# Relational graph convolution with highway output, products by seven-block Winograd scheme

A Trainium2 kernel in Tile, and a series of changes to it. Each change is traced through the code, then its result is given.

The kernel normalises each block of `x`, applies a ReLU, and stores the rows in `h_dram` and transposed operands in `h_op`. Each `step` multiplies one pair of blocks by one weight matrix with seven half-size block products on PE, drained from PSUM by ACT and DVE, while the next matrix is loaded and combined in `wbuf` between the products. Beside the first steps, the generator `index` ranks the edges by matmul counts, scatters them into `table`, and sorts the nodes of each of three relation groups by edge count. Beside the later steps, `edges` gathers rows of `y` slot by slot through GpSimd and accumulates them into `u`, with an `If` block for nodes that have more edges than planned. The last product forms the part of the gate that comes from `u`; Tile supplies the semaphores and slots, and the Python interleaving sets the written order.

## The inputs

The reference program's inputs, by name, type and shape:

~~~text
x: float32 [1250, 1024]
src: int32 [20000]
dst: int32 [20000]
edge_type_8: int32 [20000]
L0_gnn_weight: float32 [8, 1024, 1024]
L0_gnn_root: float32 [1024, 1024]
L0_gnn_bias: float32 [1024]
L0_gnn_w_gate: float32 [2048, 1024]
L0_gnn_b_gate: float32 [1024]
~~~

## The kernel

This version passes the check below.

~~~python
from contextlib import ExitStack
from itertools import zip_longest
import concourse.bass as bass
import concourse.tile as tile
from concourse import mybir
from concourse.masks import make_identity
from concourse._compat import with_exitstack
F32 = mybir.dt.float32
BF16 = mybir.dt.bfloat16
I32 = mybir.dt.int32
AF = mybir.ActivationFunctionType
OP = mybir.AluOpType
AX = mybir.AxisListType
EPS = 1e-5
@with_exitstack
def tile_rgcn_highway(
    ctx: ExitStack,
    tc: tile.TileContext,
    x: bass.AP,
    src: bass.AP,
    dst: bass.AP,
    etype: bass.AP,
    weight: bass.AP,
    root: bass.AP,
    bias: bass.AP,
    w_gate: bass.AP,
    b_gate: bass.AP,
    out: bass.AP,
):
    nc = tc.nc
    P = 128
    N, D = x.shape
    R = weight.shape[0]
    E = src.shape[0]
    KC = D // P
    KQ = KC // 2
    Q = D // 2
    ND = -(-N // P)
    NP = ND // 2
    NCH = -(-E // P)
    EL = E - (NCH - 1) * P
    G = 3
    R0 = (0, 3, 6, R)
    K = ((20, 10, 8, 7, 7, 6, 5, 5, 4, 3), (20, 10, 8, 7, 7, 6, 5, 5, 4, 3),
         (16, 7, 6, 5, 4, 4, 3, 3, 2, 2))
    SLOTS = max(max(k) for k in K)
    WIDE = SLOTS + R
    MORE = 4
    KEYS = ND * P
    NHI = G * ND
    NTB = R * ND
    FAR = 1 << 20
    CG = 4
    A11, A12, A22, S1, S2, S3, S4 = range(7)
    A21 = S3
    def nrows(d):
        return min(P, N - d * P)
    def block(d):
        return slice(d * P, d * P + nrows(d))
    def nedges(c):
        return P if c < NCH - 1 else EL
    const = ctx.enter_context(tc.tile_pool(name="const", bufs=1))
    keep = ctx.enter_context(tc.tile_pool(name="keep", bufs=1))
    wpool = ctx.enter_context(tc.tile_pool(name="wpool", bufs=1))
    rows = ctx.enter_context(tc.tile_pool(name="rows", bufs=4))
    dram = ctx.enter_context(tc.tile_pool(name="dram", bufs=1, space=bass.MemoryType.DRAM))
    psum = ctx.enter_context(tc.tile_pool(name="psum", bufs=1, space=bass.MemoryType.PSUM))
    h_dram = dram.tile([N, D], F32, name="h_dram")
    u_dram = dram.tile([N, D], F32, name="u_dram")
    hr_dram = dram.tile([N, D], F32, name="hr_dram")
    z_dram = dram.tile([N, D], F32, name="z_dram")
    keys_dram = dram.tile([NCH * P], I32, name="keys_dram")
    los_dram = dram.tile([NCH * P], I32, name="los_dram")
    y = [dram.tile([(R0[g + 1] - R0[g]) * N, D], F32, name=f"y{g}") for g in range(G)]
    table = dram.tile([G * KEYS * WIDE, 1], I32, name="table")
    table_more = dram.tile([G * KEYS * MORE, 1], I32, name="table_more")
    val_dram = dram.tile([G, KEYS], F32, name="val_dram")
    node_dram = [dram.tile([KEYS, 1], I32, name=f"node_dram{g}") for g in range(G)]
    def bank():
        return psum.tile([P, 512], F32, name="ps", bufs=6)
    wbuf = [wpool.tile([P, KQ, Q], F32, name=f"w{i}") for i in range(9)]
    class Factors:
        def __init__(self, w, old=None):
            self.w, self.old = w, old
        def load(self, i, j, to):
            queue = nc.scalar if self.old else nc.sync
            queue.dma_start(to, self.w[i * Q:(i + 1) * Q, j * Q:(j + 1) * Q]
                            .rearrange("(k p) n -> p k n", p=P))
            return to
        def load_first(self):
            old = self.old
            if old is None:
                free = wbuf
                self.place = dict(b11=free[0], t3=free[1], b22=free[2], t1=free[3], t2=free[4],
                                  b21=free[5], t4=free[6])
                self.spare = free[7:]
            else:
                p = old.place
                self.place = dict(b11=old.spare[0], t3=old.spare[1], b22=p["b11"], t1=p["t1"],
                                  t2=p["t2"], b21=p["b22"], t4=p["t3"])
                self.spare = [p["b21"], p["t4"]]
            p = self.place
            self.of = {A11: p["b11"], A12: p["b21"], S4: p["b22"], S1: p["t1"], S2: p["t2"],
                       S3: p["t3"], A22: p["t4"]}
            self.load(0, 0, p["b11"])
            self.load(0, 1, p["t3"])
        def load_b22(self):
            self.load(1, 1, self.place["b22"])
        def load_b21(self):
            self.load(1, 0, self.place["b21"])
        def make_t1(self):
            p = self.place
            nc.vector.tensor_sub(p["t1"], p["t3"], p["b11"])
        def make_t2_t3(self):
            p = self.place
            nc.vector.tensor_sub(p["t2"], p["b22"], p["t1"])
            nc.vector.tensor_sub(p["t3"], p["b22"], p["t3"])
        def make_t4(self):
            p = self.place
            nc.vector.tensor_sub(p["t4"], p["b21"], p["t2"])
    def transposed(aop, part, of, n):
        for half, to in enumerate(((A11, A12), (A21, A22))[part]):
            p = bank().rearrange("p (k f) -> p k f", k=KQ)
            for i in range(KQ):
                k = KQ * half + i
                nc.tensor.transpose(p[:, i, :n], of[:n, k * P:(k + 1) * P], ident[:n, :n])
            copy = nc.vector.tensor_copy if half else nc.scalar.copy
            copy(aop[:, to, :, :n], p[:, :, :n])
            if n < P:
                nc.gpsimd.memset(aop[:, to, :, n:], 0.0)
    def left(aop):
        nc.vector.tensor_add(aop[:, S1], aop[:, A21], aop[:, A22])
        nc.vector.tensor_sub(aop[:, S2], aop[:, S1], aop[:, A11])
        nc.vector.tensor_sub(aop[:, S3], aop[:, A11], aop[:, A21])
        nc.vector.tensor_sub(aop[:, S4], aop[:, A12], aop[:, S2])
    def product(aop, w, to, between=lambda j: None):
        c11, c12 = to[0][:, :Q], to[0][:, Q:]
        c21, c22 = to[1][:, :Q], to[1][:, Q:]
        step = [0]
        def add(b, i, fresh=False):
            for k in range(KQ):
                nc.tensor.matmul(b, aop[:, i, k, :], w.of[i][:, k, :], start=(fresh and k == 0),
                                 stop=(k == KQ - 1), skip_group_check=True)
        def done():
            between(step[0])
            step[0] += 1
        b, c = bank(), bank()
        add(b, A11, True)
        nc.scalar.copy(c11, b)
        done()
        add(c, S1, True)
        nc.scalar.copy(c22, c)
        done()
        add(b, S2)
        nc.scalar.copy(c12, b)
        done()
        add(c, S4)
        nc.vector.tensor_add(c12, c12, c)
        done()
        add(b, S3)
        d = rows.tile([P, Q], F32, name="part", bufs=2)
        nc.scalar.copy(d, b)
        nc.vector.tensor_add(c22, c22, d)
        done()
        a = bank()
        add(a, A12, True)
        nc.vector.tensor_add(c11, c11, a)
        done()
        add(b, A22)
        nc.scalar.copy(c21, b)
        done()
    mats = [weight[0], root] + [weight[r] for r in range(1, R)] + [w_gate[D:, :], w_gate[:D, :]]
    ROOT = 1
    NM = len(mats)
    fac = []
    for w in mats:
        fac.append(Factors(w, fac[-1] if fac else None))
    def step(s, i, between=lambda j: None):
        def beside(j):
            new = fac[s + 1]
            if i == 0 and j == 2 and s > 0:
                fac[s].make_t4()
            if i == 0 and j == 3:
                new.load_first()
            if i == NP - 1:
                if j == 0:
                    new.load_b22()
                elif j == 1:
                    new.make_t1()
                elif j == 3:
                    new.load_b21()
                elif j == 5:
                    new.make_t2_t3()
            between(j)
        t = [rows.tile([P, D], F32, name="row") for _ in range(2)]
        product(h_op[i], fac[s], t, between=beside)
        for part in range(2):
            d = i + part * NP
            n = nrows(d)
            at = slice(d * P, d * P + n)
            if s == NM - 2:
                to = z_dram[at, :]
            elif s == ROOT:
                to = hr_dram[at, :]
            else:
                r = s - (s > ROOT)
                g = max(k for k in range(G) if R0[k] <= r)
                o = (r - R0[g]) * N + d * P
                to = y[g][o:o + n, :]
            nc.sync.dma_start(to, t[part][:n])
    steps = iter([(s, i) for s in range(NM - 1) for i in range(NP)])
    ident = const.tile([P, P], F32, name="ident")
    make_identity(nc, ident)
    eps = const.tile([P, 1], F32, name="eps")
    nc.gpsimd.memset(eps, EPS)
    key_col = const.tile([P, NCH], F32, name="key_col")
    row_col = const.tile([P, NCH], I32, name="row_col")
    rank = const.tile([P, NCH], F32, name="rank")
    node = const.tile([P, G, ND], I32, name="node")
    node_key = const.tile([P, G, ND], I32, name="node_key")
    idx = const.tile([P, G, ND, WIDE], I32, name="idx")
    rcp = idx.bitcast(F32)[:, :, :, SLOTS:]
    w_of = const.tile([P, G, ND, SLOTS], F32, name="w_of")
    most = const.tile([P, 2], F32, name="most")
    n_pass = const.tile([1, 1], I32, name="n_pass")
    h_op = [keep.tile([P, 7, KQ, P], F32, name=f"h_op{i}") for i in range(NP)]
    def rows_of(to, of, at):
        nc.gpsimd.indirect_dma_start(
            out=to, out_offset=None, in_=of,
            in_offset=bass.IndirectOffsetOnAxis(ap=at, axis=0))
    def to_rows(of, frm, at, group):
        ins = nc.gpsimd.indirect_dma_start(
            out=of, out_offset=bass.IndirectOffsetOnAxis(ap=at, axis=0), in_=frm, in_offset=None)
        tc.declare_no_dep(ins.ins, group=group, reason="rows differ")
        tc.add_to_no_dep_group(group, ins.ins)
    def slot_rows(g, of, to):
        for d in range(ND):
            rows_of(to[:, d, :], of, node_key[:, g, d:d + 1])
    def slot_weights(g, at, w, t, drc):
        n = at.shape[2]
        for r in range(R0[g], R0[g + 1]):
            by, to = rcp[:, g, :, r], w
            if r > R0[g]:
                by, to = drc, t
                nc.vector.tensor_sub(drc, rcp[:, g, :, r], rcp[:, g, :, r - 1])
            nc.vector.scalar_tensor_tensor(to, at, float((r - R0[g]) * N),
                                           by[:, :, None].to_broadcast([P, ND, n]),
                                           op0=OP.is_ge, op1=OP.mult)
            if r > R0[g]:
                nc.vector.tensor_add(w, w, t)
        nc.vector.scalar_tensor_tensor(w, at, float(FAR), w, op0=OP.is_lt, op1=OP.mult)
    table_rows = table.rearrange("(k s) o -> k (s o)", s=WIDE)
    more_rows = table_more.rearrange("(k s) o -> k (s o)", s=MORE)
    with ExitStack() as early:
        ix1 = early.enter_context(tc.tile_pool(name="ix1", bufs=1))
        first_part = early.enter_context(ExitStack())
        xpool = first_part.enter_context(tc.tile_pool(name="xpool", bufs=3))
        def load_x(i):
            ts = []
            for part in range(2):
                d = i + part * NP
                n = nrows(d)
                t = xpool.tile([P, D], F32, name="xt")
                nc.sync.dma_start(t[:n], x[d * P:d * P + n, :])
                ts.append(t)
            return ts
        def normed(i, ts):
            for part in range(2):
                d = i + part * NP
                n = nrows(d)
                xt = ts[part]
                st = xpool.tile([P, 2, 6], F32, name="st")
                for j in range(2):
                    nc.vector.bn_stats(st[:n, j, :], xt[:n, j * Q:(j + 1) * Q])
                mv = xpool.tile([P, 2], F32, name="mv")
                nc.vector.bn_aggr(mv[:n], st[:n].rearrange("p a b -> p (a b)"))
                sd = xpool.tile([P, 1], F32, name="sd")
                nc.scalar.activation(sd[:n], mv[:n, 1:2], AF.Sqrt, bias=eps[:n])
                rs = xpool.tile([P, 1], F32, name="rs")
                nc.vector.reciprocal(rs[:n], sd[:n])
                less = xpool.tile([P, 1], F32, name="less")
                nc.vector.scalar_tensor_tensor(less[:n], mv[:n, 0:1], -1.0, rs[:n],
                                               op0=OP.mult, op1=OP.mult)
                nc.scalar.activation(xt[:n], xt[:n], AF.Relu, scale=rs[:n], bias=less[:n])
                nc.sync.dma_start(h_dram[d * P:d * P + n, :], xt[:n])
        def factored(i, ts):
            for part in range(2):
                transposed(h_op[i], part, ts[part], nrows(i + part * NP))
            left(h_op[i])
        xs = {0: load_x(0)}
        fac[0].load_first()
        fac[0].load_b22()
        fac[0].load_b21()
        xs[1] = load_x(1)
        normed(0, xs[0])
        factored(0, xs[0])
        fac[0].make_t1()
        fac[0].make_t2_t3()
        fac[0].make_t4()
        tb_col = ix1.tile([P, NCH], F32, name="tb_col")
        less_lo = ix1.tile([P, NCH], F32, name="less_lo")
        hi_col = ix1.tile([P, NCH], F32, name="hi_col")
        first = ix1.tile([P, NCH], F32, name="first")
        io = ix1.tile([P, P], F32, name="io")
        pid = ix1.tile([P, 1], F32, name="pid")
        less_pid = ix1.tile([P, 1], F32, name="less_pid")
        before = ix1.tile([P, P], F32, name="before")
        runs = ix1.tile([P, NHI + NTB], F32, name="runs")
        def columns():
            with tc.tile_pool(name="ix0", bufs=1) as ix0:
                far = ix0.tile([P, G * ND * WIDE // 4], I32, name="far")
                nc.gpsimd.memset(far, FAR)
                for t in table.rearrange("(a p f) o -> a p (f o)", a=4, p=P):
                    nc.sync.dma_start(t, far)
                C2 = NCH - P
                ed, f = {}, {}
                for name, of, pad in (("dst", dst, G * KEYS), ("typ", etype, R), ("src", src, 0)):
                    t = ix0.tile([P, 2, P], I32, name=f"e_{name}")
                    nc.gpsimd.memset(t[:, 1, :], pad)
                    nc.sync.dma_start(t[:, 0, :], of[:P * P].rearrange("(c p) -> c p", p=P))
                    nc.sync.dma_start(t[:C2 - 1, 1, :],
                                        of[P * P:(NCH - 1) * P].rearrange("(c p) -> c p", p=P))
                    nc.sync.dma_start(t[C2 - 1:C2, 1, :EL], of[None, (NCH - 1) * P:])
                    ed[name] = t
                yield
                for name in ("dst", "typ", "src"):
                    f[name] = ix0.tile([P, 2, P], F32, name=f"f_{name}")
                    nc.vector.tensor_copy(f[name], ed[name])
                late = ix0.tile([P, 2, P], F32, name="late")
                nc.vector.tensor_single_scalar(late, f["typ"], float(R0[1]), op=OP.is_ge)
                for g in range(2, G):
                    nc.vector.scalar_tensor_tensor(late, f["typ"], float(R0[g]), late,
                                                   op0=OP.is_ge, op1=OP.add)
                key = ix0.tile([P, 2, P], F32, name="key")
                nc.vector.scalar_tensor_tensor(key, late, float(KEYS), f["dst"],
                                               op0=OP.mult, op1=OP.add)
                key_i = ix0.tile([P, 2, P], I32, name="key_i")
                nc.vector.tensor_copy(key_i, key)
                lo_i = ix0.tile([P, 2, P], I32, name="lo_i")
                nc.vector.tensor_single_scalar(lo_i, key_i, P - 1, op=OP.bitwise_and)
                for to, of in ((keys_dram, key_i), (los_dram, lo_i)):
                    nc.sync.dma_start(to[:P * P].rearrange("(c p) -> c p", p=P), of[:, 0, :])
                    nc.sync.dma_start(to[P * P:].rearrange("(c p) -> c p", p=P), of[:C2, 1, :])
                yield
                blk_i = ix0.tile([P, 2, P], I32, name="blk_i")
                nc.vector.tensor_single_scalar(blk_i, ed["dst"], 7, op=OP.arith_shift_right)
                blk = ix0.tile([P, 2, P], F32, name="blk")
                nc.vector.tensor_copy(blk, blk_i)
                row = ix0.tile([P, 2, P], F32, name="row")
                nc.vector.scalar_tensor_tensor(row, f["typ"], float(N), f["src"],
                                               op0=OP.mult, op1=OP.add)
                for g in range(1, G):
                    less = late
                    nc.vector.tensor_scalar(less, f["typ"], float(R0[g]),
                                            float((R0[g - 1] - R0[g]) * N),
                                            op0=OP.is_ge, op1=OP.mult)
                    nc.vector.tensor_add(row, row, less)
                tb = ix0.tile([P, 2, P], F32, name="tb")
                nc.vector.scalar_tensor_tensor(tb, f["typ"], float(ND), blk,
                                               op0=OP.mult, op1=OP.add)
                yield
                for of, to in ((key, key_col), (row, row_col), (tb, tb_col)):
                    p = bank()
                    nc.tensor.transpose(p[:, :P], of[:, 0, :], ident)
                    nc.tensor.transpose(p[:, P:P + C2], of[:C2, 1, :], ident[:C2, :C2])
                    nc.vector.tensor_copy(to, p[:, :NCH])
                yield
                kcol_i = ix0.tile([P, NCH], I32, name="kcol_i")
                nc.vector.tensor_copy(kcol_i, key_col)
                part_i = ix0.tile([P, NCH], I32, name="part_i")
                nc.vector.tensor_single_scalar(part_i, kcol_i, P - 1, op=OP.bitwise_and)
                nc.vector.tensor_single_scalar(less_lo, part_i, -1.0, op=OP.mult)
                nc.vector.tensor_single_scalar(part_i, kcol_i, 7, op=OP.arith_shift_right)
                nc.vector.tensor_copy(hi_col, part_i)
                nc.vector.tensor_single_scalar(first, key_col, float(WIDE), op=OP.mult)
                nc.gpsimd.iota(io, pattern=[[1, P]], base=0, channel_multiplier=0,
                               allow_small_or_imprecise_dtypes=True)
                nc.gpsimd.iota(pid, pattern=[[0, 1]], base=0, channel_multiplier=1,
                               allow_small_or_imprecise_dtypes=True)
                nc.vector.tensor_scalar(before, io, pid, None, op0=OP.is_lt)
                nc.vector.tensor_single_scalar(less_pid, pid, -1.0, op=OP.mult)
                yield
        def slots(ix):
            now = {}
            seen = {-1: ix.tile([P, CG, NHI + NTB], F32, name="seen", bufs=3)}
            nc.vector.memset(seen[-1][:, CG - 1, :], 0.0)
            ng = -(-NCH // CG)
            def chunks(j):
                return range(j * CG, min(j * CG + CG, NCH))
            def one_hots(j):
                c0, c1 = j * CG, chunks(j)[-1] + 1
                m = c1 - c0
                is_lo = ix.tile([P, CG, P], BF16, name="is_lo")
                for i in range(m):
                    nc.scalar.activation(is_lo[:, i, :], io, AF.Abs,
                                         bias=less_lo[:, c0 + i:c0 + i + 1])
                nc.scalar.activation(is_lo[:, :m, :], is_lo[:, :m, :], AF.Relu, scale=-1.0,
                                     bias=1.0)
                is_at = ix.tile([P, CG, NHI + NTB], BF16, name="is_at", bufs=4)
                for t, of, width in ((is_at[:, :, :NHI], hi_col, NHI),
                                     (is_at[:, :, NHI:], tb_col, NTB)):
                    nc.vector.tensor_tensor(t[:, :m, :],
                                            of[:, c0:c1, None].to_broadcast([P, m, width]),
                                            io[:, None, :width].to_broadcast([P, m, width]),
                                            op=OP.is_equal)
                now[j] = dict(is_lo=is_lo, is_at=is_at)
            def count(j):
                cs, o = chunks(j), now[j]
                m = len(cs)
                p = psum.tile([P, CG, P], F32, name="ps_n", bufs=1)[:, :, :NHI + NTB]
                for i in range(m):
                    nc.tensor.matmul(p[:, i, :], o["is_lo"][:, i, :], o["is_at"][:, i, :],
                                     start=True, stop=True)
                seen[j] = ix.tile([P, CG, NHI + NTB], F32, name="seen", bufs=3)
                for i in range(m):
                    was = seen[j][:, i - 1, :] if i else seen[j - 1][:, CG - 1, :]
                    nc.vector.tensor_add(seen[j][:, i, :], was, p[:, i, :])
                if j == ng - 1:
                    nc.vector.tensor_copy(runs, seen[j][:, m - 1, :])
            def load_keys(j):
                c0, m = j * CG, len(chunks(j))
                for name, of in (("k_bc", keys_dram), ("l_bc", los_dram)):
                    t = now[j][name] = ix.tile([P, CG, P], I32, name=name, bufs=3)
                    nc.sync.dma_start(t[:, :m, :].rearrange("p c e -> p (c e)"),
                                      of[None, c0 * P:(c0 + m) * P].to_broadcast([P, m * P]))
            def as_int(j):
                m = len(chunks(j))
                s_i = now[j]["s_i"] = ix.tile([P, CG, NHI], I32, name="s_i")
                nc.scalar.copy(s_i[:, 0, :], seen[j - 1][:, CG - 1, :NHI])
                if m > 1:
                    nc.scalar.copy(s_i[:, 1:m, :], seen[j][:, :m - 1, :NHI])
            def split(j):
                m, o = len(chunks(j)), now[j]
                s_2 = o["s_2"] = ix.tile([P, CG, 2, NHI], I32, name="s_2")
                for a, mask in enumerate((-P, P - 1)):
                    nc.vector.tensor_single_scalar(s_2[:, :m, a, :], o["s_i"][:, :m, :], mask,
                                                   op=OP.bitwise_and)
            def as_bf16(j):
                m, o = len(chunks(j)), now[j]
                s_b = o["s_b"] = ix.tile([P, CG, 2, NHI], BF16, name="s_b")
                nc.scalar.copy(s_b[:, :m], o["s_2"][:, :m])
            def to_los(j):
                m, o = len(chunks(j)), now[j]
                to_lo = o["to_lo"] = ix.tile([P, CG, P], BF16, name="to_lo")
                nc.scalar.activation(to_lo[:, :m, :], o["l_bc"][:, :m, :], AF.Abs, bias=less_pid)
                nc.scalar.activation(to_lo[:, :m, :], to_lo[:, :m, :], AF.Relu, scale=-1.0,
                                     bias=1.0)
            def place(j):
                cs, o = chunks(j), now.pop(j)
                m, c0 = len(cs), cs[0]
                c1 = c0 + m
                p = psum.tile([P, 512], F32, name="ps_q", bufs=1)
                for i in range(m):
                    nc.tensor.matmul(p[:, i * 2 * NHI:(i + 1) * 2 * NHI], o["to_lo"][:, i, :],
                                     o["s_b"][:, i].rearrange("p a b -> p (a b)"),
                                     start=True, stop=True)
                q = p[:, :CG * 2 * NHI].rearrange("p (c a b) -> p c a b", a=2, b=NHI)
                own = ix.tile([P, CG, 2, NHI], F32, name="own", bufs=1)
                nc.vector.tensor_tensor(
                    own[:, :m], q[:, :m],
                    o["is_at"][:, :m, None, :NHI].to_broadcast([P, m, 2, NHI]), op=OP.mult)
                o2 = ix.tile([P, CG], F32, name="o2")
                nc.vector.reduce_sum(o2[:, :m], own[:, :m].rearrange("p c a b -> p c (a b)"),
                                     axis=AX.X)
                for i, c in enumerate(cs):
                    junk = ix.tile([P, P], F32, name="junk", bufs=1)
                    nc.vector.scalar_tensor_tensor(junk, o["k_bc"][:, i, :], key_col[:, c:c + 1],
                                                   before, op0=OP.is_equal, op1=OP.mult,
                                                   accum_out=rank[:, c:c + 1])
                nc.vector.tensor_add(rank[:, c0:c1], rank[:, c0:c1], o2[:, :m])
                over = ix.tile([P, CG], F32, name="over")
                nc.vector.tensor_single_scalar(over[:, :m], rank[:, c0:c1], float(SLOTS),
                                               op=OP.is_ge)
                at = ix.tile([P, CG], F32, name="at")
                nc.vector.tensor_add(at[:, :m], first[:, c0:c1], rank[:, c0:c1])
                at_i = ix.tile([P, CG], I32, name="at_i")
                nc.vector.scalar_tensor_tensor(at_i[:, :m], over[:, :m], float(FAR), at[:, :m],
                                               op0=OP.mult, op1=OP.add)
                for i, c in enumerate(cs):
                    n = nedges(c)
                    ins = nc.gpsimd.indirect_dma_start(
                        out=table[:, :],
                        out_offset=bass.IndirectOffsetOnAxis(ap=at_i[:n, i:i + 1], axis=0),
                        in_=row_col[:n, c:c + 1], in_offset=None,
                        bounds_check=G * KEYS * WIDE - 1, oob_is_err=False)
                    tc.declare_no_dep(ins.ins, group="scatter", reason="each edge has its own slot")
                    tc.add_to_no_dep_group("scatter", ins.ins)
            for j in range(ng + 3):
                for f, of in ((one_hots, j), (load_keys, j - 1), (as_int, j - 2), (to_los, j - 3),
                              (None, None), (count, j - 1), (split, j - 2),
                              (None, None), (as_bf16, j - 2), (place, j - 3)):
                    if f is None:
                        yield
                    elif 0 <= of < ng:
                        f(of)
        def order():
            with tc.tile_pool(name="sort", bufs=1) as sp:
                ids = sp.tile([P, ND], I32, name="ids")
                nc.gpsimd.iota(ids, pattern=[[P, ND]], base=0, channel_multiplier=1)
                ids_f = sp.tile([P, ND], F32, name="ids_f")
                nc.vector.tensor_copy(ids_f, ids)
                val = sp.tile([P, NHI], F32, name="val")
                nc.vector.tensor_scalar(val, runs[:, :NHI], 63.0, 2048.0, op0=OP.min, op1=OP.mult)
                val3 = val.rearrange("p (g d) -> p g d", g=G)
                nc.vector.tensor_sub(val3, val3, ids_f[:, None, :].to_broadcast([P, G, ND]))
                nc.sync.dma_start(val_dram.rearrange("g (p d) -> p g d", p=P), val3)
                v_bc = sp.tile([P, G, KEYS], F32, name="v_bc")
                nc.sync.dma_start(v_bc.rearrange("p g k -> p (g k)"),
                                  val_dram.rearrange("(o g) k -> o (g k)", o=1)
                                  .to_broadcast([P, G * KEYS]))
                rc = sp.tile([P, ND, R], F32, name="rc")
                nc.vector.tensor_scalar_max(rc.rearrange("p d r -> p r d"),
                                            runs[:, NHI:].rearrange("p (r d) -> p r d", r=R), 1.0)
                nc.vector.reciprocal(rc, rc)
                for g in range(G):
                    nc.sync.dma_start(
                        table[g * KEYS * WIDE:(g + 1) * KEYS * WIDE]
                        .rearrange("(d p s) o -> p d (s o)", p=P, s=WIDE)[:, :, SLOTS:],
                        rc.bitcast(I32))
                one = sp.tile([P, 1], F32, name="one")
                nc.vector.memset(one, 1.0)
                yield
                yield
                pos = sp.tile([P, NHI], F32, name="pos")
                pos_i = sp.tile([P, G, ND], I32, name="pos_i")
                def places(g):
                    for d in range(ND):
                        c = g * ND + d
                        junk = sp.tile([P, KEYS], BF16, name="junk")
                        nc.vector.scalar_tensor_tensor(
                            junk, v_bc[:, g, :], val[:, c:c + 1], one.to_broadcast([P, KEYS]),
                            op0=OP.is_gt, op1=OP.mult, accum_out=pos[:, c:c + 1])
                        if d % 3 == 2:
                            yield
                    nc.vector.tensor_copy(pos_i[:, g, :], pos[:, g * ND:(g + 1) * ND])
                    for d in range(ND):
                        ins = nc.gpsimd.indirect_dma_start(
                            out=node_dram[g][:, :],
                            out_offset=bass.IndirectOffsetOnAxis(ap=pos_i[:, g, d:d + 1], axis=0),
                            in_=ids[:, d:d + 1], in_offset=None,
                            bounds_check=KEYS - 1, oob_is_err=False)
                        tc.declare_no_dep(ins.ins, group="nodes", reason="places differ")
                        tc.add_to_no_dep_group("nodes", ins.ins)
                    yield
                drc = sp.tile([P, ND], F32, name="drc")
                t = sp.tile([P, ND, SLOTS], F32, name="t")
                def load_nodes(g):
                    nc.sync.dma_start(node[:, g, :],
                                      node_dram[g].rearrange("(d p) o -> p (d o)", p=P))
                    yield
                    yield
                    nc.gpsimd.tensor_single_scalar(node_key[:, g, :], node[:, g, :], g * KEYS,
                                                   op=OP.add)
                    slot_rows(g, table_rows, idx[:, g])
                def weights(g):
                    slot_weights(g, idx[:, g, :, :SLOTS], w_of[:, g], t, drc)
                for g in range(G):
                    yield from places(g)
                    if g > 0:
                        yield from load_nodes(g - 1)
                    if g > 1:
                        weights(g - 2)
                yield
                yield
                yield from load_nodes(G - 1)
                weights(G - 2)
                for _ in range(6):
                    yield
                weights(G - 1)
                nc.vector.reduce_max(most[:, 0:1], runs[:, :NHI], axis=AX.X)
                far_k = sp.tile([P, NHI], F32, name="far_k")
                nc.vector.memset(far_k, 0.0)
                for g in range(G):
                    for d in range(ND):
                        if K[g][d] < SLOTS:
                            nc.vector.reduce_max(far_k[:, g * ND + d:g * ND + d + 1],
                                                 w_of[:, g, d, K[g][d]:], axis=AX.X)
                nc.vector.reduce_max(most[:, 1:2], far_k, axis=AX.X)
                yield
        def norms():
            for i in range(1, NP):
                if i + 1 < NP:
                    xs[i + 1] = load_x(i + 1)
                yield
                normed(i, xs[i])
                yield
                yield
                factored(i, xs[i])
            first_part.close()
        def index():
            for _ in zip_longest(columns(), norms()):
                yield
            with tc.tile_pool(name="ix", bufs=2) as ix:
                yield from slots(ix)
            yield from order()
        todo = index()
        going = [True]
        def on(j):
            if going[0]:
                going[0] = next(todo, 0) is None
        while going[0]:
            step(*next(steps), on)
    with ExitStack() as edges_part:
        gpool = edges_part.enter_context(tc.tile_pool(name="gpool", bufs=4))
        upool = edges_part.enter_context(tc.tile_pool(name="upool", bufs=4))
        bias_bc = edges_part.enter_context(tc.tile_pool(name="bpool", bufs=1)).tile(
            [P, D], F32, name="bias_bc")
        nc.sync.dma_start(bias_bc, bias[None, :].to_broadcast([P, D]))
        fresh = [4]
        def got():
            t = gpool.tile([P, D], F32, name="got")
            if fresh[0]:
                nc.gpsimd.memset(t, 0.0)
                fresh[0] -= 1
            return t
        def add_slot(u, g, d, k, at, w):
            n = nrows(d)
            t = got()
            nc.gpsimd.indirect_dma_start(
                out=t[:n], out_offset=None, in_=y[g][:, :],
                in_offset=bass.IndirectOffsetOnAxis(ap=at[:n, d, k:k + 1], axis=0),
                bounds_check=y[g].shape[0] - 1, oob_is_err=False)
            nc.vector.scalar_tensor_tensor(u[:n], t[:n], w[:n, d, k:k + 1], u[:n],
                                           op0=OP.mult, op1=OP.add)
        us = {}
        def u_rows(g, d):
            n = nrows(d)
            u = upool.tile([P, D], F32, name="u")
            rows_of(u[:n], (u_dram if g else hr_dram)[:, :], node[:n, g, d:d + 1])
            return u
        def edges(g, blocks):
            ahead = u_rows(g, blocks[0])
            for d in blocks:
                n = nrows(d)
                u = ahead
                if g == 0:
                    nc.vector.tensor_add(u[:n], u[:n], bias_bc[:n])
                for k in range(K[g][d]):
                    if k == min(2, K[g][d] - 1) and d < blocks[-1]:
                        ahead = u_rows(g, d + 1)
                    add_slot(u, g, d, k, idx[:, g], w_of[:, g])
                    yield
                if g < G - 1:
                    to_rows(u_dram[:, :], u[:n], node[:n, g, d:d + 1], f"u{g}")
                else:
                    us[d] = u
        def spread(e, total, parts):
            said = [0, 0]
            def between(j):
                said[0] += 1
                while said[1] < min(total, -(-total * said[0] // parts)):
                    next(e, None)
                    said[1] += 1
                if said[0] == parts:
                    for _ in e:
                        pass
            return between
        def passes_needed():
            p = bank()
            nc.tensor.transpose(p[:1, :P], most[:, 0:1], ident)
            nc.tensor.transpose(p[:1, P:2 * P], most[:, 1:2], ident)
            top = const.tile([1, 2], F32, name="top")
            nc.vector.reduce_max(top, p[:1, :2 * P].rearrange("o (a b) -> o a b", a=2), axis=AX.X)
            nc.vector.tensor_scalar(top[:, 0:1], top[:, 0:1], float(MORE - 1 - SLOTS), 0.0,
                                    op0=OP.add, op1=OP.max)
            nc.vector.tensor_single_scalar(top[:, 1:2], top[:, 1:2], 0.0, op=OP.is_gt)
            top_i = const.tile([1, 2], I32, name="top_i")
            nc.vector.tensor_copy(top_i, top)
            nc.vector.tensor_single_scalar(top_i[:, 0:1], top_i[:, 0:1], 2,
                                           op=OP.arith_shift_right)
            nc.vector.tensor_max(n_pass, top_i[:, 0:1], top_i[:, 1:2])
        s, i = next(steps)
        while s <= R0[1]:
            step(s, i)
            s, i = next(steps)
        for g in range(G - 1):
            last = R0[g + 2]
            if g == G - 2:
                passes_needed()
            pairs_left = sum(k < NP - 1 for k in range(i, NP)) + (last - s) * (NP - 1)
            beside = spread(edges(g, range(ND)), sum(K[g]), 7 * pairs_left)
            while s <= last:
                step(s, i, beside if i < NP - 1 else lambda j: None)
                s, i = next(steps)
        passes = nc.values_load(n_pass[0:1, 0:1], min_val=0, max_val=E // MORE,
                                skip_runtime_bounds_check_because="no more passes than edges")
        with tc.If(passes > 0):
            def further(g, d, ks, at, w):
                n = nrows(d)
                u = upool.tile([P, D], F32, name="u")
                rows_of(u[:n], u_dram[:, :], node[:n, g, d:d + 1])
                for k in ks:
                    add_slot(u, g, d, k, at, w)
                nc.gpsimd.indirect_dma_start(
                    out=u_dram[:, :],
                    out_offset=bass.IndirectOffsetOnAxis(ap=node[:n, g, d:d + 1], axis=0),
                    in_=u[:n], in_offset=None)
            for g in range(G):
                for d in range(ND):
                    if K[g][d] < SLOTS:
                        further(g, d, range(K[g][d], SLOTS), idx[:, g], w_of[:, g])
            scratch = got()
            used = [0]
            def part_of(n):
                used[0] += n
                return scratch[:, used[0] - n:used[0]]
            done = rank
            nc.vector.tensor_single_scalar(done, rank, float(-SLOTS), op=OP.add)
            far_more = part_of(G * ND * MORE).bitcast(I32)
            nc.gpsimd.memset(far_more, FAR)
            under, where, where_i = part_of(NCH), part_of(NCH), part_of(NCH).bitcast(I32)
            at_more = part_of(ND * MORE).bitcast(I32).rearrange("p (d k) -> p d k", k=MORE)
            w_more, t_more = [part_of(ND * MORE).rearrange("p (d k) -> p d k", k=MORE)
                              for _ in range(2)]
            drc = part_of(ND)
            with tc.For_i(0, passes, 1):
                nc.gpsimd.dma_start(table_more.rearrange("(p f) o -> p (f o)", p=P), far_more)
                nc.vector.tensor_single_scalar(under, done, 0.0, op=OP.is_lt)
                nc.vector.tensor_single_scalar(where, done, float(MORE), op=OP.is_ge)
                nc.vector.tensor_add(under, under, where)
                nc.vector.scalar_tensor_tensor(where, key_col, float(MORE), done,
                                               op0=OP.mult, op1=OP.add)
                nc.vector.scalar_tensor_tensor(where, under, float(FAR), where,
                                               op0=OP.mult, op1=OP.add)
                nc.vector.tensor_scalar_max(where_i, where, 0.0)
                for c in range(NCH):
                    n = nedges(c)
                    nc.gpsimd.indirect_dma_start(
                        out=table_more[:, :],
                        out_offset=bass.IndirectOffsetOnAxis(ap=where_i[:n, c:c + 1], axis=0),
                        in_=row_col[:n, c:c + 1], in_offset=None,
                        bounds_check=G * KEYS * MORE - 1, oob_is_err=False)
                for g in range(G):
                    slot_rows(g, more_rows, at_more)
                    slot_weights(g, at_more, w_more, t_more, drc)
                    for d in range(ND):
                        further(g, d, range(MORE), at_more, w_more)
                nc.vector.tensor_single_scalar(done, done, float(-MORE), op=OP.add)
        LG = G - 1
        def place_of(what, i, part):
            o = ("z", "d").index(what)
            if i % 2 == 0:
                w = fac[NM - 1].spare[o].rearrange("p k n -> p (k n)")
                return w[:, part * D:(part + 1) * D]
            return h_op[2 + o][:, 2 * part:2 * part + 2].rearrange("p a k f -> p (a k f)")
        def bgate_half(j):
            return h_op[2 + j][:, 6].rearrange("p k f -> p (k f)")
        def ready(i):
            aop = h_op[i % 2]
            for part in range(2):
                d = 2 * i + part
                transposed(aop, part, us[d], nrows(d))
            left(aop)
        def ready_rows(i):
            for part in range(2):
                d = 2 * i + part
                n = nrows(d)
                at = node[:n, LG, d:d + 1]
                zt, dt = place_of("z", i, part), place_of("d", i, part)
                ht, xt = got(), got()
                rows_of(zt[:n], z_dram[:, :], at)
                rows_of(ht[:n], h_dram[:, :], at)
                rows_of(xt[:n], x, at)
                nc.scalar.activation(dt[:n], us.pop(d)[:n], AF.Tanh)
                for j in range(2):
                    half = zt[:n, j * Q:(j + 1) * Q]
                    nc.vector.tensor_add(half, half, bgate_half(j)[:n])
                nc.vector.tensor_sub(dt[:n], dt[:n], ht[:n])
                nc.vector.tensor_mul(zt[:n], zt[:n], dt[:n])
                nc.vector.tensor_add(zt[:n], zt[:n], ht[:n])
                nc.vector.tensor_add(zt[:n], zt[:n], xt[:n])
        def pair_edges(i):
            if i >= NP:
                return iter(()), 0
            return edges(LG, (2 * i, 2 * i + 1)), K[LG][2 * i] + K[LG][2 * i + 1]
        between = [spread(*pair_edges(0), 7 * (NP - 2)), spread(*pair_edges(1), 7 * 2)]
        for _ in range(NP):
            def beside(j):
                between[i >= NP - 2](j)
                if i == NP - 1 and j == 3:
                    ready(0)
            step(s, i, beside)
            s, i = next(steps, (None, None))
        for j in range(2):
            nc.sync.dma_start(bgate_half(j), b_gate[None, j * Q:(j + 1) * Q].to_broadcast([P, Q]))
        ready_rows(0)
        for i in range(NP):
            e = spread(*pair_edges(i + 2), 3)
            def beside(j):
                if i == 0 and j == 2:
                    fac[NM - 1].make_t4()
                if j < 3:
                    e(j)
                elif j == 3 and i + 1 < NP:
                    ready(i + 1)
                    ready_rows(i + 1)
            t = [rows.tile([P, D], F32, name="row") for _ in range(2)]
            product(h_op[i % 2], fac[NM - 1], t, between=beside)
            for part in range(2):
                d = 2 * i + part
                n = nrows(d)
                zt, dt = place_of("z", i, part), place_of("d", i, part)
                for j in (1, 0):
                    at = slice(j * Q, (j + 1) * Q)
                    nc.vector.tensor_mul(t[part][:n, at], t[part][:n, at], dt[:n, at])
                    nc.vector.tensor_add(t[part][:n, at], t[part][:n, at], zt[:n, at])
                to_rows(out, t[part][:n], node[:n, LG, d:d + 1], "out")
_INS = ["x", "src", "dst", "edge_type_8", "L0_gnn_weight", "L0_gnn_root", "L0_gnn_bias",
        "L0_gnn_w_gate", "L0_gnn_b_gate"]
def kernel(**inputs):
    import numpy as _np
    import concourse.bacc as _bacc
    from concourse.bass_utils import run_bass_kernel_spmd as _run
    nc = _bacc.Bacc("TRN2", target_bir_lowering=False, num_devices=1)
    arrays, args = {}, []
    for name in _INS:
        a = _np.ascontiguousarray(inputs[name])
        arrays[f"in_{name}_dram"] = a
        args.append(nc.dram_tensor(f"in_{name}_dram", a.shape, mybir.dt.from_np(a.dtype),
                                   kind="ExternalInput").ap())
    args.append(nc.dram_tensor("out_0_dram", inputs["x"].shape, F32, kind="ExternalOutput").ap())
    with tile.TileContext(nc) as tc:
        tile_rgcn_highway(tc, *args)
    r = _run(nc, [arrays], core_ids=[0])
    return r.results[0]["out_0_dram"]
~~~

## The check

Each version is built for the chip and then run in the instruction-level simulator with its race detector on. The run must end, and the outputs must be finite and agree with the reference within bounds. A version can fail by a data race (a PSUM bank conflict among them), a semaphore race, a deadlock, NaN or inf, wrong values, a read of memory that it has not written, or a refusal by the build. The simulator fills memory that was never written with NaN and refuses most reads of bytes that still belong to an earlier tile. Tile gives a tile its slot at its first write; tiles of one tag take their slots in the order in which the code first writes them, while other ready work may be reordered; a deadlock over slots is found when the kernel is built.

## Change 1, to the kernel above

~~~diff
--- before.py
+++ after.py
@@ -278,10 +278,9 @@
                 nc.scalar.activation(sd[:n], mv[:n, 1:2], AF.Sqrt, bias=eps[:n])
                 rs = xpool.tile([P, 1], F32, name="rs")
                 nc.vector.reciprocal(rs[:n], sd[:n])
-                less = xpool.tile([P, 1], F32, name="less")
-                nc.vector.scalar_tensor_tensor(less[:n], mv[:n, 0:1], -1.0, rs[:n],
-                                               op0=OP.mult, op1=OP.mult)
-                nc.scalar.activation(xt[:n], xt[:n], AF.Relu, scale=rs[:n], bias=less[:n])
+                nc.vector.tensor_scalar(xt[:n], xt[:n], mv[:n, 0:1], 0.0,
+                                        op0=OP.subtract, op1=OP.max)
+                nc.scalar.activation(xt[:n], xt[:n], AF.Copy, scale=rs[:n])
                 nc.sync.dma_start(h_dram[d * P:d * P + n, :], xt[:n])
         def factored(i, ts):
             for part in range(2):
@@ -350,7 +349,7 @@
                 nc.vector.scalar_tensor_tensor(row, f["typ"], float(N), f["src"],
                                                op0=OP.mult, op1=OP.add)
                 for g in range(1, G):
-                    less = late
+                    less = ix0.tile([P, 2, P], F32, name="less")
                     nc.vector.tensor_scalar(less, f["typ"], float(R0[g]),
                                             float((R0[g - 1] - R0[g]) * N),
                                             op0=OP.is_ge, op1=OP.mult)
~~~

The change computes `normed` as a subtract-and-max on VectorE followed by a scaled `AF.Copy`, and gives `less` in `columns` its own `ix0` tile instead of `late`. Two things are to be checked: whether `nc.scalar.activation` with `AF.Copy` accepts and applies the per-partition `scale=rs[:n]`, and whether `ix0` has room for the `less` tile and its one slot is free again for each `g`.

`rs` is the reciprocal of a square root of variance plus `EPS`, so it is positive. Then rs·max(x − mean, 0) equals max((x − mean)·rs, 0), which the `AF.Relu` line computed. The Trainium skill, "ScalarE activation tables: per-element evaluation and per-set limits", lets scale be a per-partition SBUF pointer whichever table is read. `rs[:n]` is such a pointer, so `AF.Copy` scales each row, between the VectorE write of `xt` and its store.

`less` is `[P, 2, P]` in F32, 1 KiB per partition. `NCH` is at most 256, since `C2` rows fit one tile. `ix0` then holds seventeen tiles of at most 1 KiB and `far`, at most 17.8 KiB; `xpool` takes 12.5 and `ix1` at most 5.5, in all at most 35.8 KiB. Over the same outer pools the later `gpool`, `upool` and `bias_bc` take 16 + 16 + 4 = 36 KiB, so there is room.

The loop makes two trips. `nc.vector.tensor_add(row, row, less)` of the first is the last reader and precedes the second trip's `tensor_scalar`, so the one slot comes free.

Verdict: it passes the check.

Result: the version passed the check.

## Change 2, to the kernel above

~~~diff
--- before.py
+++ after.py
@@ -68,7 +68,9 @@
     h_dram = dram.tile([N, D], F32, name="h_dram")
     u_dram = dram.tile([N, D], F32, name="u_dram")
     hr_dram = dram.tile([N, D], F32, name="hr_dram")
+    hr_raw = dram.tile([N, D], F32, name="hr_raw")
     z_dram = dram.tile([N, D], F32, name="z_dram")
+    xh_dram = dram.tile([N, D], F32, name="xh_dram")
     keys_dram = dram.tile([NCH * P], I32, name="keys_dram")
     los_dram = dram.tile([NCH * P], I32, name="los_dram")
     y = [dram.tile([(R0[g + 1] - R0[g]) * N, D], F32, name=f"y{g}") for g in range(G)]
@@ -255,15 +257,12 @@
         ix1 = early.enter_context(tc.tile_pool(name="ix1", bufs=1))
         first_part = early.enter_context(ExitStack())
         xpool = first_part.enter_context(tc.tile_pool(name="xpool", bufs=3))
-        def load_x(i):
-            ts = []
-            for part in range(2):
-                d = i + part * NP
-                n = nrows(d)
-                t = xpool.tile([P, D], F32, name="xt")
-                nc.sync.dma_start(t[:n], x[d * P:d * P + n, :])
-                ts.append(t)
-            return ts
+        def load_x(i, part):
+            d = i + part * NP
+            n = nrows(d)
+            t = xpool.tile([P, D], F32, name="xt")
+            nc.sync.dma_start(t[:n], x[d * P:d * P + n, :])
+            return t
         def normed(i, ts):
             for part in range(2):
                 d = i + part * NP
@@ -287,13 +286,14 @@
             for part in range(2):
                 transposed(h_op[i], part, ts[part], nrows(i + part * NP))
             left(h_op[i])
-        xs = {0: load_x(0)}
+        xs = {0: [load_x(0, 0), load_x(0, 1)]}
         fac[0].load_first()
         fac[0].load_b22()
         fac[0].load_b21()
-        xs[1] = load_x(1)
+        xs[1] = [load_x(1, 0)]
         normed(0, xs[0])
         factored(0, xs[0])
+        xs[1].append(load_x(1, 1))
         fac[0].make_t1()
         fac[0].make_t2_t3()
         fac[0].make_t4()
@@ -580,12 +580,14 @@
         def norms():
             for i in range(1, NP):
                 if i + 1 < NP:
-                    xs[i + 1] = load_x(i + 1)
+                    xs[i + 1] = [load_x(i + 1, 0)]
                 yield
                 normed(i, xs[i])
                 yield
                 yield
                 factored(i, xs[i])
+                if i + 1 < NP:
+                    xs[i + 1].append(load_x(i + 1, 1))
             first_part.close()
         def index():
             for _ in zip_longest(columns(), norms()):
~~~

The change makes `load_x` load one block, issues each pair's second load after `factored` of the previous pair, and declares `hr_raw` and `xh_dram`, which nothing uses. Two things are to be checked: whether every `xs[i]` holds both blocks, in `part` order, before `normed(i)` reads it, and whether the three `xt` slots suffice for the tiles live at each load until `first_part.close()`.

`xs[0]` is built with parts 0 and 1 in order. `xs[1]` receives part 0 before `normed(0, xs[0])` and part 1 by `xs[1].append(load_x(1, 1))` after `factored(0, xs[0])`. In `norms`, trip `i` starts the list of pair i + 1 with part 0 and appends part 1 after `factored(i, xs[i])`, while `normed` of pair i + 1 comes one trip later. List position therefore equals `part`, and both tiles exist when `ts[part]` is read.

Number the tiles 2i + part, the order in which they are first written. With three slots, a slot is free for tile n once the tiles up to n − 3 are released. Part 1 of pair i + 1 is tile 2i + 3, for which the tiles up to 2i must be released to be sure of a slot; part 0 of pair i + 2 is tile 2i + 4, for which it is the tiles up to 2i + 1. The last of these are the two tiles of pair i, whose readers in `normed(i)` and `factored(i)` are all written before either load.

During `normed(i)` at most three tiles are live, pair i and part 0 of pair i + 1, which matches `bufs=3`. The last trip loads nothing, and `first_part.close()` follows its `factored`.

Verdict: it passes the check.

Result: the version passed the check.

## Change 3, on top of change 2

~~~diff
--- before.py
+++ after.py
@@ -28,6 +28,8 @@
     out: bass.AP,
 ):
     nc = tc.nc
+    E_ = mybir.EngineType
+    ctx.enter_context(tc.manual_schedule(engines={E_.PE, E_.DVE, E_.Activation, E_.SP}))
     P = 128
     N, D = x.shape
     R = weight.shape[0]
@@ -68,9 +70,7 @@
     h_dram = dram.tile([N, D], F32, name="h_dram")
     u_dram = dram.tile([N, D], F32, name="u_dram")
     hr_dram = dram.tile([N, D], F32, name="hr_dram")
-    hr_raw = dram.tile([N, D], F32, name="hr_raw")
     z_dram = dram.tile([N, D], F32, name="z_dram")
-    xh_dram = dram.tile([N, D], F32, name="xh_dram")
     keys_dram = dram.tile([NCH * P], I32, name="keys_dram")
     los_dram = dram.tile([NCH * P], I32, name="los_dram")
     y = [dram.tile([(R0[g + 1] - R0[g]) * N, D], F32, name=f"y{g}") for g in range(G)]
~~~

The change enters `tc.manual_schedule` for the PE, DVE, Activation and SP engines, and drops the unused DRAM tiles `hr_raw` and `xh_dram`. Two things are to be checked: whether each `xt` load on SP needs only a slot whose last readers, the `h_dram` store included, precede it in the written order, and whether the `nc.scalar` loads into `wbuf` tiles wait only for reads issued before them.

The first three `xt` loads, pair 0 and part 0 of pair 1, find three empty slots. After that, part 1 of pair i + 1 can take the slot of part 0 of pair i, and part 0 of pair i + 2 can take that of part 1 of pair i. Both loads are written after `factored(i, ...)`. The `h_dram` store of pair i lies in `normed(i, ...)`, ahead of them on SP, and the transposes lie in `factored`, ahead of them on PE. So these loads wait only for work written before them.

On `nc.scalar`, `load_first` runs at `i == 0`, `j == 3`. For `fac[1]` it fills `wbuf[7]` and `wbuf[8]`, which are fresh; afterwards it fills the `b21` and `t4` last read by `A12` and `A22` at `i == NP - 1` of the step before. `load_b22` at `j == 0` overwrites the current `b11` after the last `add(b, A11, True)`. `load_b21` at `j == 3` overwrites the current `b22`, which is `S4`, after the last `add(c, S4)`. Each reader precedes its load, so no wait points forward. The dropped tiles stood only on their declarations.

Verdict: it passes the check.

Result: the version passed the check.
